# A change to a kernel

A Trainium2 kernel in raw Bass. Each change is traced through the code before it is run; then its result is given, and at the end why.

## The inputs

From the reference program:

~~~python
kernel_name = 'mk_decoder_postln_d1_seqx_r8_d43e91'
~~~

The reference program's inputs, by name, type and shape:

~~~text
x: float32 [8, 128, 256]
ctx_2048: float32 [8, 128, 256]
L0_attn_W: float32 [512, 256]
L0_attn_b: float32 [512]
L0_xattn_time_decay: float32 [256]
L0_xattn_time_first: float32 [256]
L0_ffn_W_up: float32 [1024, 256]
L0_ffn_b_up: float32 [1024]
L0_ffn_W_down: float32 [128, 1024]
L0_ffn_b_down: float32 [128]
L0_ffn_W_q: float32 [1024, 128]
L0_ffn_keys: float32 [8, 45, 2, 64]
L0_ffn_down_embed: float32 [2048, 128]
L0_ffn_up_embed: float32 [2048, 256]
~~~

## The kernel

This version passes the check below. Parts that the changes do not touch are left out, as marked.

~~~python
from contextlib import ExitStack
import concourse.bass as bass
from concourse import mybir
F32 = mybir.dt.float32
BF16 = mybir.dt.bfloat16
I32 = mybir.dt.int32
U32 = mybir.dt.uint32
ALU = mybir.AluOpType
# ... lines 9 to 14 stand in the diff
    T = out.shape[1]
    KC = D // P
    PAR = 2
    GT = PAR * T
    GROUPS = TOK // GT
    SEQ = KC * PAR
    CROSS = W_upT.shape[1]
    CC = CROSS // P
    QC = W_qT.shape[1] // P
    HH, DK, PH, NK = keys_T.shape
    HEADS = QC
    HALVES = 2
    K8 = 8
    SLOTS = HEADS * K8
    NB = 16
    NROW = P
    BANKP = 16
    NBANK = T // BANKP
    NQ = 4
    QP = T // NQ
    EPS = 1e-5
    NEG = -1e38
    half_rows = (slice(0, SLOTS), slice(SLOTS, 2 * SLOTS))
    assert 2 * SLOTS == P and PAR * NB * BANKP == 512 and D == 256
    with ExitStack() as ctx:
        def sb(name, shape, dt):
            return ctx.enter_context(nc.sbuf_tensor(name, shape, dt))
        def sem(name):
            return ctx.enter_context(nc.semaphore(name))
# ... lines 44 to 55 left out
        keys = sb("keys", [P, PH, HH * NK], F32)
        deT = sb("deT", [P, NROW, NB], F32)
        ue = sb("ue", [P, NB, D], F32)
        ident = sb("ident", [P, P], F32)
        mean_w = sb("mean_w", [P, P], F32)
        row_id = sb("row_id", [P, 1], F32)
# ... lines 62 to 67 stand in the diff
        xT = sb("xT", [P, KC, GT], F32)
        vT = sb("vT", [P, KC, GT], F32)
        gates = sb("gates", [P, SEQ, T], F32)
        y = sb("y", [P, KC, GT], F32)
        sq = sb("sq", [P, KC, GT], F32)
        x1 = sb("x1", [P, KC, GT], F32)
        W = KC * GT
        aa = sb("aa", [P, W + 1], F32)
        x2 = aa[:, 1:W + 1].rearrange("p (k t) -> p k t", k=KC)
        x2keep = sb("x2keep", [P, KC, GT], F32)
        rstd = sb("rstd", [P, GT], F32)
        scr = sb("scr", [P, 2 * CC * GT], F32)
        tanh_gv = scr[:, 0:2 * W]
# ... lines 81 to 90 left out
        h1 = scr[:, 0:CC * GT].rearrange("p (c t) -> p c t", c=CC)
        hz = scr[:, CC * GT:2 * CC * GT].rearrange("p (c t) -> p c t", c=CC)
        qT = hz
        hT = sb("hT", [P, GT], F32)
        NS = PAR * SLOTS
        sval = sb("sval", [P, PAR, HALVES, HEADS, K8], F32)
        sidx = sb("sidx", [P, PAR, HALVES, HEADS, K8], U32)
# ... lines 98 to 112 left out
        pT = sb("pT", [P, T], F32)
        oh_row = sb("oh_row", [P, T, P], BF16)
        oh_rowT = sb("oh_rowT", [P, 2, NROW, QP], BF16)
        oh_col = sb("oh_col", [P, NB, T], BF16)
# ... lines 117 to 123 stand in the diff
        w3 = sb("w3", [P, 3, T], BF16)
        wcol = sb("wcol", [P, 2, 3, PAR * NB, QP], BF16)
# ... lines 126 to 132 stand in the diff
        Z_hi = Z[:, :, :].bitcast(BF16).rearrange("p b (t e) -> p b t e", e=2)
        Zr_hi = Zr[:, :, :].bitcast(BF16).rearrange("p b (t e) -> p b t e", e=2)
        bank = [ctx.enter_context(nc.psum_tensor(f"bank{i}", [P, 512], F32)) for i in range(8)]
        ps_pair = (bank[1], bank[2])
        ps_out = (bank[0], bank[1])
        ps_ring = (bank[3], bank[4], bank[6], bank[7])
        ps_ln = bank[5]
# ... lines 140 to 142 left out
        s_const = sem("constants_ready")
# ... lines 144 to 149 left out
        s_exp_step = sem("expert_vector_step")
        s_y = sem("ln_input_ready")
        s_mean = sem("mean_ready")
        s_cen = sem("centred_ready")
        s_sq = sem("squares_ready")
        s_var = sem("variance_ready")
        s_ve = sem("variance_eps_ready")
        s_rstd = sem("rstd_ready")
        s_ln = sem("ln_ready")
# ... lines 159 to 164 left out
        s_up = sem("up_ready")
        s_act_h = sem("tanh_h_ready")
        s_h1 = sem("h1_ready")
# ... lines 168 to 171 left out
        s_sim = sem("sim_ready")
        s_simused = sem("sim_used")
# ... lines 174 to 176 left out
        s_abpT = sem("slots_transposed")
        s_slotT = sem("slots_stored")
        s_scr = sem("rows_in_dram")
        s_ib = sem("rows_broadcast")
        s_ohr = sem("onehot_row_ready")
        s_ohrT = sem("onehot_rowT_ready")
        s_z = sem("z_ready")
        s_zst = sem("z_stored")
        s_zr = sem("z_rest_ready")
        s_zl = sem("z_low_ready")
        s_keep = sem("x2_kept")
        s_g = sem("gathered_ready")
        s_gused = sem("gathered_used")
        s_m = sem("expert_input_ready")
        s_tw = sem("expert_tanh_ready")
        s_wcol = sem("weighted_cols_ready")
        s_a = sem("token_weights_ready")
        s_ast = sem("token_weights_stored")
        s_out = sem("out_ready")
        s_vo = sem("out_variance_ready")
# ... lines 197 to 204 stand in the diff
            sp.dma_start(ba[:, :], attn_b).then_inc(s_w[0], 16)
            sp.dma_start(decay[:, :], time_decay).then_inc(s_w[1], 16)
            sp.dma_start(first[:, :], time_first).then_inc(s_w[1], 16)
            sp.dma_start(bup[:, :], b_up).then_inc(s_w[1], 16)
            sp.dma_start(wup[:, :, :], W_upT.rearrange("(k p) d -> p k d", p=P)).then_inc(s_w[2], 16)
            sp.dma_start(wdn[:, :, :], W_downT.rearrange("(k p) d -> p k d", p=P)).then_inc(s_w[3], 16)
            sp.dma_start(bdn[:, :], b_down).then_inc(s_w[3], 16)
            sp.dma_start(wq[:, :], W_qT).then_inc(s_w[4], 16)
            sp.wait_ge(s_cst_pool, 2)
            for hh in range(HH):
                sp.dma_start(keys[hh * DK:(hh + 1) * DK, :, hh * NK:(hh + 1) * NK], keys_T[hh]).then_inc(s_w[4], 16)
# ... lines 216 to 238 stand in the diff
            nc.gpsimd.memset(aa[:, 0:1], 0.0)
            nc.gpsimd.memset(bb[:, 0:1], 0.0)
# ... lines 241 to 244 left out
            nc.gpsimd.iota(row_id[:, :], [[0, 1]], base=0, channel_multiplier=1, allow_small_or_imprecise_dtypes=True)
            nc.gpsimd.iota(iota8[:, :], [[1, K8]], base=0, channel_multiplier=0, allow_small_or_imprecise_dtypes=True)
            nc.gpsimd.iota(iota_a[:, :, :], [[1, NROW // 2], [0, QP]], base=0, channel_multiplier=0,
# ... lines 248 to 275 stand in the diff
            act.wait_ge(s_w[0], 32)
            nc.scalar.activation(w_neg[:, :], decay[:, :], ACT.Exp)
# ... lines 278 to 285 stand in the diff
                                         bias=ba_half[:, k:k + 1], scale=0.5)
                act.wait_ge(s_params, g * 2 + 2)
                for k in range(KC):
                    last = nc.scalar.activation(tanh_gv[:, W + k * GT:W + (k + 1) * GT],
# ... lines 290 to 336 stand in the diff
            def carry_wait():
                nc.vector.memset(spare[:, carriers[0]:carriers[0] + 1], 0.0)
                carriers[0] += 1
            def stepper(step_sem, per_group):
                count = [0]
                def step(g, ins, before_plain=False):
                    count[0] += 1
                    ins.then_inc(step_sem, 1)
                    dve.wait_ge(step_sem, g * per_group + count[0])
                    if before_plain:
                        carry_wait()
                def restart():
                    assert count[0] in (0, per_group), count[0]
# ... lines 350 to 383 stand in the diff
                    nc.vector.tensor_scalar(uk[:, c * GT:(c + 1) * GT], x1[:, c, :], first[:, c:c + 1], None, ALU.add)
                dve.wait_ge(s_pmax, g + 1)
                nc.vector.tensor_tensor(eb[:, W:2 * W], k, pmax[:, 1:W + 1], ALU.subtract)
                dve.wait_ge(s_pt, g + 1)
                for c in range(KC):
                    last = nc.vector.scalar_tensor_tensor(
                        eb[:, c * GT:(c + 1) * GT], pt[:, c * GT:(c + 1) * GT], w_neg[:, c:c + 1],
                        pmax[:, 1 + c * GT:1 + (c + 1) * GT], ALU.add, ALU.subtract)
                last.then_inc(s_ebx, 1)
                dve.wait_ge(s_ebx, g + 1)
# ... lines 394 to 404 stand in the diff
                mix_step(g, nc.vector.tensor_tensor(den, ea[:, 0:W], bb[:, 0:W], ALU.mult))
                nc.vector.tensor_tensor(num, num, uk, ALU.add)
                mix_step(g, nc.vector.tensor_tensor(den, den, ea[:, W:2 * W], ALU.add))
# ... lines 408 to 435 stand in the diff
                        sval[:, r, 0].unsqueeze(3).broadcast_to([P, HEADS, K8, K8]),
                        sval[:, r, 1].unsqueeze(2).broadcast_to([P, HEADS, K8, K8]), ALU.add)
                mix_step(g, last, True)
# ... lines 439 to 443 left out
                nc.vector.tensor_tensor(esc[:, :, :], sc2, sc2[:, :, 0:1].broadcast_to([P, PAR * HEADS, K8]),
                                        ALU.subtract).then_inc(s_top, 1)
# ... lines 446 to 452 left out
                for xy in range(2):
                    mix_step(g, nc.vector.tensor_tensor(pick, pij[:, xy, :].unsqueeze(2).broadcast_to([P, NS, K8]),
                                                    iota8[:, :].unsqueeze(1).broadcast_to([P, NS, K8]), ALU.is_equal))
                    for r in range(PAR):
                        pr = pick[:, r * SLOTS:(r + 1) * SLOTS, :].rearrange("p (h k) i -> p h k i", h=HEADS)
                        last = nc.vector.tensor_tensor(
                            pr, pr, sidx[:, r, xy].unsqueeze(2).broadcast_to([P, HEADS, K8, K8]), ALU.mult)
                    mix_step(g, last)
                    mix_step(g, nc.vector.tensor_reduce(ixy[:, xy, :], pick, AX_X, ALU.add))
                mix_step(g, nc.vector.scalar_tensor_tensor(flat[:, :], ixy[:, 0, :], float(NK), ixy[:, 1, :],
# ... lines 463 to 470 stand in the diff
                mix_step(g, nc.vector.tensor_reduce(esum[:, :], esc[:, :, :], AX_X, ALU.add))
                mix_step(g, nc.vector.reciprocal(esum[:, :], esum[:, :]))
                nc.vector.tensor_tensor(abp[:, 2, :].rearrange("p (s k) -> p s k", k=K8), esc[:, :, :],
# ... lines 474 to 489 stand in the diff
                        oh_col[:, :, n * QP:(n + 1) * QP],
# ... lines 491 to 518 stand in the diff
                exp_step(g, nc.vector.tensor_copy(w3[:, 0, :], wr[:, 0, :]))
# ... lines 520 to 546 stand in the diff
            dve.wait_ge(s_setup, 1)
# ... lines 548 to 669 stand in the diff
    import concourse.bacc as bacc
# ... lines 671 to 677 left out
    B, T, D = x.shape
# ... lines 679 to 703 left out
~~~

## The check

Each version is built for the chip and then run in the instruction-level simulator with its race detector on. The run must end, and the outputs must be finite and agree with the reference within bounds. A version can fail by a data race, a semaphore race, a deadlock, NaN or inf, wrong values, a read of memory that it has not written, or a refusal by the build. The simulator fills memory that was never written with NaN and refuses most reads of bytes that still belong to an earlier tile. The race detector takes semaphore waits and drains, with what follows from them, as order. Queue order serves between TensorE's matmuls and transposes, except in the row-tile case below; on another engine it does not order a compute instruction's write after an earlier compute instruction's read, whatever the distance. It also counts as data races, when nothing orders them, two engines on one PSUM bank and 32-partition quadrant, reads included; two matmuls from different row tiles of one tiling mode into one bank and quadrant; and two Pool instructions in which different Q7 cores both read or both write the same 16 partitions, the cores being counted from each operand's start partition. A wait on an engine's compute instruction covers its earlier compute instructions. Most reads of SBUF or PSUM bytes last written under another tensor's name are refused, padding included.

## Change 1, to the kernel above

~~~diff
--- before.py
+++ after.py
@@ -9,6 +9,43 @@
 ACT = mybir.ActivationFunctionType
 AX_X = mybir.AxisListType.X
 P = 128
+def seq(which, *names):
+    out = []
+    for n in names:
+        out.append((which, n) if isinstance(n, str) else (which, *n))
+    return out
+def rng(name, a, b):
+    return [(name, i) for i in range(a, b)]
+MIX = seq("m", "load", "attn", ("mean", 0), ("var", 0), "wkv1", "wkv2", "wkv3", ("mean", 1), ("var", 1),
+          *rng("up", 0, 4), "down", "query", ("sim", 0), ("best", 0), ("sim", 1), ("best", 1), "choose", "rows")
+def gat(a, b):
+    o = []
+    for i in range(a, b):
+        o += [("gather", i)]
+        if i:
+            o += [("gather_sum", i - 1)]
+    if b == 8:
+        o += [("gather_sum", 7)]
+    return o
+def spr(n):
+    return [("rowT", n)] * (n >= 2) + [("wcols", n), ("spread", 2 * n), ("spread", 2 * n + 1)]
+def zz():
+    o = []
+    for n in range(8):
+        o += [("z", n)]
+        if n % 2:
+            o += [("zrest", n // 2)]
+    return o
+EXP = seq("e", "keep", *zz(), "slots", "col", *rng("row", 0, 4), ("rowT", 0), ("rowT", 1), *gat(0, 8), "weigh",
+          *spr(0), *spr(1), *spr(2), *spr(3), ("outp", 0), ("outp", 1), ("finish", 0), ("finish", 1), "store")
+BODY = (seq("m", "load") + seq("e", "keep", *zz(), "slots") + seq("m", "attn") + seq("e", "col", ("row", 0), ("row", 1))
+        + seq("m", ("mean", 0)) + seq("e", *gat(0, 2), ("row", 2), ("row", 3)) + seq("m", ("var", 0))
+        + seq("e", *gat(2, 4)) + seq("m", "wkv1") + seq("e", *gat(4, 8)) + seq("m", "wkv2") + seq("e", "weigh", ("rowT", 0), ("wcols", 0), ("spread", 0), ("spread", 1))
+        + seq("m", "wkv3") + seq("e", ("rowT", 1), *spr(1)) + seq("m", ("mean", 1)) + seq("e", ("rowT", 2), ("wcols", 2))
+        + seq("m", ("var", 1)) + seq("e", ("spread", 4), ("spread", 5)) + seq("m", *rng("up", 0, 4))
+        + seq("e", *spr(3)) + seq("m", "down", "query") + seq("e", ("outp", 0))
+        + seq("m", ("sim", 0), ("sim", 1), ("best", 0)) + seq("e", ("outp", 1)) + seq("m", ("best", 1)) + seq("e", ("finish", 0), ("finish", 1), "store")
+        + seq("m", "choose", "rows"))
 def decoder_kernel(nc, xT_in, ctxT_in, attn_WT, attn_b, time_decay, time_first, W_upT, b_up, W_downT, b_down,
                    W_qT, keys_T, down_embed_T, up_embed, out, a_scratch):
     D, TOK = xT_in.shape
@@ -62,6 +99,7 @@
         iota_a = sb("iota_a", [P, NROW // 2, QP], BF16)
         iota8 = sb("iota8", [P, K8], F32)
         minus_half = sb("minus_half", [P, 1], F32)
+        eps = sb("eps", [P, 1], F32)
         start_pat = sb("start_pat", [P, SEQ, T], F32)
         decay_pat = sb("decay_pat", [P, SEQ, T], F32)
         warm = sb("warm", [P, 1], F32)
@@ -117,7 +155,7 @@
         Z = sb("Z", [P, NB, GT], F32)
         Zr = sb("Zr", [P, NB, GT], F32)
         A = Zr[:, :, :].rearrange("p b (r t) -> p r b t", r=PAR)
-        zsel = sb("zsel", [P, BANKP, NB], F32)
+        zsel = sb("zsel", [P, 2, BANKP, NB], F32)
         zs = sb("zs", [P, T], F32)
         tw = sb("tw", [P, T], F32)
         wr = sb("wr", [P, 2, T], F32)
@@ -126,7 +164,7 @@
         stats = sb("stats", [P, PAR, 6], F32)
         mv = sb("mv", [P, PAR, 2], F32)
         vo = sb("vo", [P, PAR], F32)
-        spare = sb("spare", [P, 16], F32)
+        spare = sb("spare", [P, 32], F32)
         ob = sb("ob", [P, PAR, D], F32)
         Zh = Z[:, :, :].bitcast(BF16).rearrange("p b (r t e) -> p t r b e", r=PAR, e=2)
         Zrh = Zr[:, :, :].bitcast(BF16).rearrange("p b (r t e) -> p t r b e", r=PAR, e=2)
@@ -197,8 +235,20 @@
         s_ro = sem("out_rstd_ready")
         s_ob = sem("out_normed")
         s_store = sem("out_stored")
+        BASE, DMA_BASE = 1, 16
+        primed = (s_keep, s_y, s_slotT, s_abpT, s_zst, s_g, s_a, s_ast, s_out, s_ob)
+        def emit(eng, pieces, restart=None):
+            def run(order, mix, exp):
+                for which, name, *arg in order:
+                    if name in pieces:
+                        pieces[name](mix if which == "m" else exp, *arg)
+                if restart:
+                    restart()
+            run(MIX, 0, None)
+            with eng.Fori(0, GROUPS - 1) as g:
+                run(BODY, g + 1, g)
+            run(EXP, None, GROUPS - 1)
         block = ctx.enter_context(nc.Block())
-        N_W = (3, 3, 2, 2, 2, 2)
         @block.sync
         def _(sp):
             sp.dma_start(wa[:, :, :], attn_WT.rearrange("(k p) d -> p k d", p=P)).then_inc(s_w[0], 16)
@@ -216,23 +266,30 @@
             sp.dma_start(deT[:, :, :].rearrange("p a b -> p (a b)"), down_embed_T).then_inc(s_w[5], 16)
             sp.dma_start(ue[:, :, :].rearrange("p b d -> p (b d)"),
                          up_embed.rearrange("(a b) d -> a (b d)", b=NB)).then_inc(s_w[5], 16)
-            with sp.Fori(0, GROUPS) as g:
+            def rows(g):
                 sp.wait_ge(s_abp, g + 1)
                 sp.dma_start(a_scratch[bass.ds(g, 1), :, :].rearrange("o t s -> t (o s)"), a16[:, :]).then_inc(s_scr, 16)
-                sp.wait_ge(s_g, g * NBANK)
+                sp.wait_ge(s_g, g * NBANK + BASE)
+                sp.wait_ge(s_store, g * 16 + DMA_BASE)
                 sp.wait_ge(s_scr, g * 16 + 16)
                 sp.dma_start(oh_row[:, :, :].rearrange("p t s -> p (t s)"),
                              a_scratch[bass.ds(g, 1), :, :].rearrange("o t s -> o (t s)").broadcast_to([P, T * P])
                              ).then_inc(s_ib, 16)
-                sp.wait_ge(s_ob, g * PAR + PAR)
+            def store(g):
+                sp.wait_ge(s_ob, g * PAR + PAR + BASE)
                 sp.dma_start(out.rearrange("(g r) t d -> g t r d", r=PAR)[bass.ds(g, 1)].rearrange("o t r d -> (o t) r d"),
                              ob[:, :, :]).then_inc(s_store, 16)
-            sp.wait_ge(s_store, 16 * GROUPS)
+            emit(sp, dict(rows=rows, store=store))
+            sp.wait_ge(s_store, 16 * GROUPS + DMA_BASE)
         @block.gpsimd
         def _(pool):
+            for s in primed:
+                pool.sem_inc(s, BASE)
+            pool.sem_inc(s_store, DMA_BASE)
             nc.gpsimd.memset(keys[:, :, :], 0.0).then_inc(s_cst_pool, 1)
             nc.gpsimd.memset(ident[:, :], 0.0).then_inc(s_cst_pool, 1)
             nc.gpsimd.memset(minus_half[:, :], -0.5)
+            nc.gpsimd.memset(eps[:, :], EPS)
             nc.gpsimd.memset(mean_w[:, :], 1.0 / D)
             nc.gpsimd.memset(wcol[:, :, :, :, :], 0.0)
             nc.gpsimd.memset(pmax[:, 0:1], 0.0)
@@ -248,28 +305,24 @@
                            allow_small_or_imprecise_dtypes=True)
             nc.gpsimd.affine_select(out=ident[:, :], in_=ident[:, :], compare_op=ALU.not_equal, fill=1.0,
                                     base=0, pattern=[[-1, P]], channel_multiplier=1).then_inc(s_const, 1)
-            with pool.Fori(0, GROUPS) as g:
-                pool.wait_ge(s_y, g * 2)
+            def load(g):
+                pool.wait_ge(s_y, g * 2 + BASE)
                 cols = bass.ds(g * GT, GT)
                 pool.dma_start(xT[:, :, :], xT_in.rearrange("(k p) t -> p k t", p=P)[:, :, cols]).then_inc(s_x, 16)
                 pool.dma_start(vT[:, :, :], ctxT_in.rearrange("(k p) t -> p k t", p=P)[:, :, cols]).then_inc(s_ctx, 16)
+            def wkv1(g):
                 pool.wait_ge(s_pmax, g + 1)
                 nc.gpsimd.tensor_tensor(pt[:, :], pmax[:, 0:W], start_pat[:, :, :].rearrange("p s t -> p (s t)"),
                                         ALU.add).then_inc(s_pt, 1)
-                for n in range(NQ):
-                    c = slice(n * NB // NQ, (n + 1) * NB // NQ)
-                    pool.wait_ge(s_zr, g * NQ + n + 1)
-                    nc.gpsimd.tensor_tensor(Z_hi[:, c, :, 0], Zr[:, c, :], Zr_hi[:, c, :, 1],
-                                            ALU.subtract).then_inc(s_zl, 1)
-                for r in range(PAR):
-                    pool.wait_ge(s_vo, g * PAR + r + 1)
-                    nc.gpsimd.tensor_tensor(vo[:, r:r + 1], vo[:, r:r + 1], minus_half[:, 0:1], ALU.pow).then_inc(s_ro, 1)
-        def act_norm(act, g, n):
-            d = (x1, x2)[n]
-            act.wait_ge(s_cen, g * 2 + n + 1)
-            nc.scalar.activation(sq[:, :, :], d[:, :, :], ACT.Square).then_inc(s_sq, 1)
-            act.wait_ge(s_ve, g * 2 + n + 1)
-            nc.scalar.activation(rstd[:, :], rstd[:, :], ACT.Sqrt).then_inc(s_rstd, 1)
+            def zrest(g, n):
+                c = slice(n * NB // NQ, (n + 1) * NB // NQ)
+                pool.wait_ge(s_zr, g * NQ + n + 1)
+                nc.gpsimd.tensor_tensor(Z_hi[:, c, :, 0], Zr[:, c, :], Zr_hi[:, c, :, 1],
+                                        ALU.subtract).then_inc(s_zl, 1)
+            def finish(g, r):
+                pool.wait_ge(s_vo, g * PAR + r + 1)
+                nc.gpsimd.tensor_tensor(vo[:, r:r + 1], vo[:, r:r + 1], minus_half[:, 0:1], ALU.pow).then_inc(s_ro, 1)
+            emit(pool, dict(load=load, wkv1=wkv1, zrest=zrest, finish=finish))
         @block.scalar
         def _(act):
             act.wait_ge(s_w[1], 48)
@@ -278,8 +331,9 @@
             nc.scalar.mul(ba_half[:, :], ba[:, :], 0.5)
             nc.scalar.mul(bup_half[:, :], bup[:, :], 0.5).then_inc(s_neg, 1)
             act.wait_ge(s_neg, 1)
+            act.wait_ge(s_const, 1)
             act.wait_ge(s_w[3], 32)
-            with act.Fori(0, GROUPS) as g:
+            def attn(g):
                 act.wait_ge(s_params, g * 2 + 1)
                 for k in range(KC):
                     nc.scalar.activation(tanh_gv[:, k * GT:(k + 1) * GT], ps_ring[0][:, k * GT:(k + 1) * GT], ACT.Tanh,
@@ -290,47 +344,60 @@
                                                 ps_ring[1][:, k * GT:(k + 1) * GT], ACT.Tanh,
                                                 bias=ba[:, KC + k:KC + k + 1])
                 last.then_inc(s_gv, 1)
-                act_norm(act, g, 0)
+            def mean(g, n):
+                act.wait_ge(s_cen, g * 2 + n + 1)
+                nc.scalar.activation(sq[:, :, :], (x1, x2)[n][:, :, :], ACT.Square).then_inc(s_sq, 1)
+            def var(g, n):
+                act.wait_ge(s_var, g * 2 + n + 1)
+                nc.scalar.activation(rstd[:, :], ps_ln[:, GT:2 * GT], ACT.Sqrt, bias=eps[:, 0:1]).then_inc(s_rstd, 1)
+            def wkv1(g):
                 act.wait_ge(s_ebx, g + 1)
                 nc.scalar.activation(eb, eb, ACT.Exp).then_inc(s_eb, 1)
                 act.wait_ge(s_eax, g + 1)
                 nc.scalar.activation(ea, ea, ACT.Exp).then_inc(s_ea, 1)
-                act_norm(act, g, 1)
+            def keep(g):
                 act.wait_ge(s_ln, g * 2 + 2)
-                act.wait_ge(s_out, g * PAR)
+                act.wait_ge(s_out, g * PAR + BASE)
                 nc.scalar.copy(x2keep[:, :, :], x2[:, :, :]).then_inc(s_keep, 1)
-                for c in range(CC):
-                    act.wait_ge(s_up, g * (CC // 2) + c // 2 + 1)
-                    ps = ps_ring[c // 2][:, (c % 2) * GT:(c % 2 + 1) * GT]
+            def up(g, j):
+                act.wait_ge(s_up, g * (CC // 2) + j + 1)
+                for c in (2 * j, 2 * j + 1):
+                    ps = ps_ring[j][:, (c % 2) * GT:(c % 2 + 1) * GT]
                     nc.scalar.activation(hz[:, c, :], ps, ACT.Identity, bias=bup_half[:, c:c + 1], scale=0.5)
                     last = nc.scalar.activation(h1[:, c, :], ps, ACT.Tanh, bias=bup_half[:, c:c + 1], scale=0.5)
-                    if c % 2:
-                        last.then_inc(s_act_h, 1)
+                last.then_inc(s_act_h, 1)
+            def down(g):
                 act.wait_ge(s_down, g + 1)
                 nc.scalar.activation(hT[:, :], ps_ln[:, 0:GT], ACT.Identity, bias=bdn[:, 0:1]).then_inc(s_h, 1)
+            def query(g):
                 for j in range(QC // 2):
                     act.wait_ge(s_q, g * (QC // 2) + j + 1)
                     nc.scalar.copy(qT[:, 2 * j:2 * j + 2, :].rearrange("p c t -> p (c t)"),
                                    ps_ring[j][:, :]).then_inc(s_qT, 1)
-                for n in range(NBANK):
-                    act.wait_ge(s_z, g * NBANK + n + 1)
-                    if n == 0:
-                        act.wait_ge(s_g, g * NBANK)
-                    nc.scalar.copy(Z[:, 2 * n:2 * n + 2, :].rearrange("p b t -> p (b t)"),
-                                   ps_ring[n % 4][:, :]).then_inc(s_zst, 1)
+            def z(g, n):
+                act.wait_ge(s_z, g * NBANK + n + 1)
+                if n == 0:
+                    act.wait_ge(s_g, g * NBANK + BASE)
+                nc.scalar.copy(Z[:, 2 * n:2 * n + 2, :].rearrange("p b t -> p (b t)"),
+                               ps_ring[n % 4][:, :]).then_inc(s_zst, 1)
+            def choose(g):
                 act.wait_ge(s_top, g + 1)
                 nc.scalar.activation(esc[:, :, :], esc[:, :, :], ACT.Exp).then_inc(s_esc, 1)
-                act.wait_ge(s_abpT, g + 1)
+            def slots(g):
+                act.wait_ge(s_abpT, g + 1 + BASE)
                 nc.scalar.copy(aT[:, :], ps_ln[:, 0:T])
                 nc.scalar.copy(bT[:, :], ps_ln[:, T:2 * T])
                 nc.scalar.copy(pT[:, :], ps_ln[:, 2 * T:3 * T]).then_inc(s_slotT, 1)
+            def weigh(g):
                 act.wait_ge(s_m, g + 1)
                 nc.scalar.activation(tw[:, :], zs[:, :], ACT.Tanh).then_inc(s_tw, 1)
-                for n in range(NBANK):
-                    act.wait_ge(s_a, g * NBANK + n + 1)
-                    nc.scalar.copy(A[:, :, :, n * BANKP:(n + 1) * BANKP].rearrange("p r b t -> p t r b"),
-                                   ps_pair[n % 2][:, :].rearrange("p (t r b) -> p t r b", t=BANKP, r=PAR)
-                                   ).then_inc(s_ast, 1)
+            def spread(g, n):
+                act.wait_ge(s_a, g * NBANK + n + 1 + BASE)
+                nc.scalar.copy(A[:, :, :, n * BANKP:(n + 1) * BANKP].rearrange("p r b t -> p t r b"),
+                               ps_pair[n % 2][:, :].rearrange("p (t r b) -> p t r b", t=BANKP, r=PAR)
+                               ).then_inc(s_ast, 1)
+            emit(act, dict(attn=attn, mean=mean, var=var, wkv1=wkv1, keep=keep, up=up, down=down, query=query, z=z,
+                           choose=choose, slots=slots, weigh=weigh, spread=spread))
         @block.vector
         def _(dve):
             carriers = [0]
@@ -350,34 +417,32 @@
                     count[0] = 0
                 return step, restart
             mix_step, mix_restart = stepper(s_mix_step, 27)
-            exp_step, exp_restart = stepper(s_exp_step, 18)
+            exp_step, exp_restart = stepper(s_exp_step, 11)
             def flat2(t):
                 return t[:, :, :].rearrange("p k t -> p (k t)")
-            def layer_norm(g, n):
-                d = (x1, x2)[n]
+            def mean(g, n):
                 dve.wait_ge(s_mean, g * 2 + n + 1)
-                nc.vector.tensor_tensor(d[:, :, :], y[:, :, :],
+                nc.vector.tensor_tensor((x1, x2)[n][:, :, :], y[:, :, :],
                                         ps_ln[:, 0:GT].unsqueeze(1).broadcast_to([P, KC, GT]),
                                         ALU.subtract).then_inc(s_cen, 1)
-                dve.wait_ge(s_var, g * 2 + n + 1)
-                mix_step(g, nc.vector.tensor_scalar(rstd[:, :], ps_ln[:, GT:2 * GT], EPS, None, ALU.add))
-                nc.vector.reciprocal(rstd[:, :], rstd[:, :]).then_inc(s_ve, 1)
+            def var(g, n):
+                d = (x1, x2)[n]
+                dve.wait_ge(s_cen, g * 2 + n + 1)
                 dve.wait_ge(s_rstd, g * 2 + n + 1)
-                dve.wait_ge(s_cen, g * 2 + n + 1)
+                mix_step(g, nc.vector.reciprocal(rstd[:, :], rstd[:, :]))
                 nc.vector.tensor_tensor(d[:, :, :], d[:, :, :], rstd[:, :].unsqueeze(1).broadcast_to([P, KC, GT]),
                                         ALU.mult).then_inc(s_ln, 1)
-                dve.wait_ge(s_ln, g * 2 + n + 1)
-            def mixer(g):
+            def attn(g):
                 dve.wait_ge(s_gv, g + 1)
                 mix_step(g, nc.vector.tensor_scalar(gates[:, :, 1:T],
-                                                tanh_gv[:, 0:W].rearrange("p (s t) -> p s t", t=T)[:, :, 1:T],
-                                                0.5, 0.5, ALU.mult, ALU.add))
+                                                    tanh_gv[:, 0:W].rearrange("p (s t) -> p s t", t=T)[:, :, 1:T],
+                                                    0.5, 0.5, ALU.mult, ALU.add))
                 mix_step(g, nc.vector.tensor_tensor_scan(flat2(y), gates[:, :, :].rearrange("p s t -> p (s t)"),
-                                                     tanh_gv[:, W:2 * W], 0.0, ALU.mult, ALU.add))
+                                                         tanh_gv[:, W:2 * W], 0.0, ALU.mult, ALU.add))
                 nc.vector.tensor_tensor(y[:, :, :], y[:, :, :], xT[:, :, :], ALU.add).then_inc(s_y, 1)
-                layer_norm(g, 0)
-            def wkv(g):
-                k = flat2(x1)
+            k = flat2(x1)
+            def wkv1(g):
+                dve.wait_ge(s_ln, g * 2 + 1)
                 nc.vector.tensor_tensor_scan(pmax[:, 1:W + 1], decay_pat[:, :, :].rearrange("p s t -> p (s t)"),
                                              k, 0.0, ALU.add, ALU.max).then_inc(s_pmax, 1)
                 for c in range(KC):
@@ -394,11 +459,14 @@
                 mix_step(g, nc.vector.tensor_tensor(q, pt[:, :], uk, ALU.max))
                 nc.vector.tensor_tensor(ea[:, 0:W], pt[:, :], q, ALU.subtract)
                 nc.vector.tensor_tensor(ea[:, W:2 * W], uk, q, ALU.subtract).then_inc(s_eax, 1)
+            def wkv2(g):
                 dve.wait_ge(s_eb, g + 1)
                 dve.wait_ge(s_ctx, g * 16 + 16)
                 mix_step(g, nc.vector.tensor_tensor(kv, eb[:, W:2 * W], flat2(vT), ALU.mult))
+                dve.wait_ge(s_keep, g + BASE)
                 nc.vector.tensor_tensor_scan(aa[:, 1:W + 1], eb[:, 0:W], kv, 0.0, ALU.mult, ALU.add)
                 nc.vector.tensor_tensor_scan(bb[:, 1:W + 1], eb[:, 0:W], eb[:, W:2 * W], 0.0, ALU.mult, ALU.add)
+            def wkv3(g):
                 dve.wait_ge(s_ea, g + 1)
                 mix_step(g, nc.vector.tensor_tensor(num, ea[:, W:2 * W], flat2(vT), ALU.mult))
                 nc.vector.tensor_tensor(uk, ea[:, 0:W], aa[:, 0:W], ALU.mult)
@@ -408,28 +476,26 @@
                 mix_step(g, nc.vector.reciprocal(den, den))
                 mix_step(g, nc.vector.tensor_tensor(num, num, den, ALU.mult))
                 nc.vector.tensor_tensor(flat2(y), num, k, ALU.add).then_inc(s_y, 1)
-                layer_norm(g, 1)
-            def ffn(g):
-                for j in range(CC // 2):
-                    dve.wait_ge(s_act_h, g * (CC // 2) + j + 1)
-                    c = slice(2 * j, 2 * j + 2)
-                    nc.vector.scalar_tensor_tensor(h1[:, c, :], h1[:, c, :], 1.0, hz[:, c, :],
-                                                   ALU.add, ALU.mult).then_inc(s_h1, 1)
+            def up(g, j):
+                dve.wait_ge(s_act_h, g * (CC // 2) + j + 1)
+                c = slice(2 * j, 2 * j + 2)
+                nc.vector.scalar_tensor_tensor(h1[:, c, :], h1[:, c, :], 1.0, hz[:, c, :],
+                                               ALU.add, ALU.mult).then_inc(s_h1, 1)
+            def halves_best(g, r):
+                dve.wait_ge(s_sim, g * PAR + r + 1)
+                carry_wait()
+                for hf in range(HALVES):
+                    ps = ps_ring[2 * r + hf]
+                    for h in range(HEADS):
+                        last = nc.vector.max(sval[:, r, hf, h, :], ps[:, h * NK:(h + 1) * NK])
+                mix_step(g, last, True)
+                for hf in range(HALVES):
+                    ps = ps_ring[2 * r + hf]
+                    for h in range(HEADS):
+                        last = nc.vector.max_index(sidx[:, r, hf, h, :], sval[:, r, hf, h, :],
+                                                   ps[:, h * NK:(h + 1) * NK])
+                last.then_inc(s_simused, 1)
             def choose(g):
-                for r in range(PAR):
-                    dve.wait_ge(s_sim, g * PAR + r + 1)
-                    carry_wait()
-                    for hf in range(HALVES):
-                        ps = ps_ring[2 * r + hf]
-                        for h in range(HEADS):
-                            last = nc.vector.max(sval[:, r, hf, h, :], ps[:, h * NK:(h + 1) * NK])
-                    mix_step(g, last, True)
-                    for hf in range(HALVES):
-                        ps = ps_ring[2 * r + hf]
-                        for h in range(HEADS):
-                            last = nc.vector.max_index(sidx[:, r, hf, h, :], sval[:, r, hf, h, :],
-                                                       ps[:, h * NK:(h + 1) * NK])
-                    last.then_inc(s_simused, 1)
                 for r in range(PAR):
                     last = nc.vector.tensor_tensor(
                         sums[:, r].rearrange("p h (i j) -> p h i j", i=K8),
@@ -463,8 +529,7 @@
                                                        ALU.mult, ALU.add))
                 nc.vector.tensor_scalar(ab_i[:, 0, :], flat[:, :], 4, None, ALU.arith_shift_right)
                 mix_step(g, nc.vector.tensor_scalar(ab_i[:, 1, :], flat[:, :], NB - 1, None, ALU.bitwise_and))
-                dve.wait_ge(s_scr, g * 16)
-                dve.wait_ge(s_abpT, g)
+                dve.wait_ge(s_abpT, g + BASE)
                 nc.vector.tensor_copy(a16[:, :], ab_i[:, 0, :])
                 nc.vector.tensor_copy(abp[:, 0:2, :], ab_i[:, :, :])
                 dve.wait_ge(s_esc, g + 1)
@@ -474,16 +539,16 @@
                                         esum[:, :].unsqueeze(2).broadcast_to([P, PAR * HEADS, K8]),
                                         ALU.mult).then_inc(s_abp, 1)
             def rowT(g, n):
-                dve.wait_ge(s_a, g * NBANK + max(n - 1, 0) * 2)
+                dve.wait_ge(s_a, g * NBANK + max(n - 1, 0) * 2 + BASE)
                 for hf, src in ((0, aT), (1, aT_hi)):
                     last = nc.vector.tensor_tensor(
                         oh_rowT[:, n % 2, hf * NROW // 2:(hf + 1) * NROW // 2, :],
                         src[:, n * QP:(n + 1) * QP].unsqueeze(1).broadcast_to([P, NROW // 2, QP]),
                         iota_a[:, :, :], ALU.is_equal)
                 last.then_inc(s_ohrT, 1)
-            def experts(g):
-                dve.wait_ge(s_slotT, g + 1)
-                dve.wait_ge(s_a, g * NBANK)
+            def col(g):
+                dve.wait_ge(s_slotT, g + 1 + BASE)
+                dve.wait_ge(s_a, g * NBANK + BASE)
                 nc.vector.tensor_scalar(aT_hi[:, :], aT[:, :], -float(NROW // 2), None, ALU.add)
                 for n in range(NQ):
                     last = nc.vector.tensor_tensor(
@@ -491,28 +556,30 @@
                         bT[:, n * QP:(n + 1) * QP].unsqueeze(1).broadcast_to([P, NB, QP]),
                         iota_a[:, 0:NB, :], ALU.is_equal)
                 exp_step(g, last)
-                dve.wait_ge(s_out, g * PAR)
-                for n in range(NQ):
-                    c = slice(n * NB // NQ, (n + 1) * NB // NQ)
-                    dve.wait_ge(s_zst, g * NBANK + 2 * n + 2)
-                    nc.vector.tensor_tensor(Zr[:, c, :], Z[:, c, :], Z_hi[:, c, :, 1],
-                                            ALU.subtract).then_inc(s_zr, 1)
+            def zrest(g, n):
+                if n == 0:
+                    dve.wait_ge(s_out, g * PAR + BASE)
+                c = slice(n * NB // NQ, (n + 1) * NB // NQ)
+                dve.wait_ge(s_zst, g * NBANK + 2 * n + 2 + BASE)
+                nc.vector.tensor_tensor(Zr[:, c, :], Z[:, c, :], Z_hi[:, c, :, 1], ALU.subtract).then_inc(s_zr, 1)
+            def row(g, n):
                 dve.wait_ge(s_ib, g * 16 + 16)
-                for n in range(NQ):
-                    o = oh_row[:, n * QP:(n + 1) * QP, :]
-                    nc.vector.tensor_scalar(o, o, row_id[:, 0:1], None, ALU.is_equal).then_inc(s_ohr, 1)
-                rowT(g, 0)
-                rowT(g, 1)
-                for n in range(NBANK):
-                    dve.wait_ge(s_g, g * NBANK + n + 1)
-                    ps = ps_pair[n % 2][:, :].rearrange("p (t r b) -> p t r b", t=BANKP, r=PAR)
-                    for r, rows in enumerate(half_rows):
-                        last = nc.vector.tensor_tensor(
-                            zsel[rows, :, :], ps[rows, :, r, :],
-                            oh_col[rows, :, n * BANKP:(n + 1) * BANKP].rearrange("p b t -> p t b"), ALU.mult)
-                    last.then_inc(s_gused, 1)
-                    dve.wait_ge(s_gused, g * NBANK + n + 1)
-                    exp_step(g, nc.vector.tensor_reduce(zs[:, n * BANKP:(n + 1) * BANKP], zsel[:, :, :], AX_X, ALU.add))
+                o = oh_row[:, n * QP:(n + 1) * QP, :]
+                nc.vector.tensor_scalar(o, o, row_id[:, 0:1], None, ALU.is_equal).then_inc(s_ohr, 1)
+            def gather(g, n):
+                dve.wait_ge(s_g, g * NBANK + n + 1 + BASE)
+                ps = ps_pair[n % 2][:, :].rearrange("p (t r b) -> p t r b", t=BANKP, r=PAR)
+                for r, rows in enumerate(half_rows):
+                    last = nc.vector.tensor_tensor(
+                        zsel[rows, n % 2, :, :], ps[rows, :, r, :],
+                        oh_col[rows, :, n * BANKP:(n + 1) * BANKP].rearrange("p b t -> p t b"), ALU.mult)
+                last.then_inc(s_gused, 1)
+            def gather_sum(g, n):
+                dve.wait_ge(s_gused, g * NBANK + n + 1)
+                last = nc.vector.tensor_reduce(zs[:, n * BANKP:(n + 1) * BANKP], zsel[:, n % 2, :, :], AX_X, ALU.add)
+                if n == NBANK - 1:
+                    exp_step(g, last)
+            def weigh(g):
                 nc.vector.scalar_tensor_tensor(zs[:, :], zs[:, :], 0.5, pT[:, :], ALU.mult, ALU.mult).then_inc(s_m, 1)
                 dve.wait_ge(s_tw, g + 1)
                 exp_step(g, nc.vector.scalar_tensor_tensor(wr[:, 0, :], tw[:, :], 1.0, zs[:, :], ALU.add, ALU.mult))
@@ -520,27 +587,24 @@
                 exp_step(g, nc.vector.tensor_tensor(wr[:, 1, :], wr[:, 0, :], w3[:, 0, :], ALU.subtract))
                 exp_step(g, nc.vector.tensor_copy(w3[:, 1, :], wr[:, 1, :]))
                 exp_step(g, nc.vector.tensor_tensor(w3[:, 2, :], wr[:, 1, :], w3[:, 1, :], ALU.subtract))
-                for n in range(NQ):
-                    if n >= 2:
-                        rowT(g, n)
-                    for i in range(3):
-                        for r, rows in enumerate(half_rows):
-                            last = nc.vector.tensor_tensor(
-                                wcol[rows, n % 2, i, r * NB:(r + 1) * NB, :], oh_col[rows, :, n * QP:(n + 1) * QP],
-                                w3[rows, i, n * QP:(n + 1) * QP].unsqueeze(1).broadcast_to([SLOTS, NB, QP]),
-                                ALU.mult)
-                    last.then_inc(s_wcol, 1)
-            def finish(g):
-                for r in range(PAR):
-                    dve.wait_ge(s_out, g * PAR + r + 1)
-                    ps = ps_out[r][:, 0:D]
-                    exp_step(g, nc.vector.bn_stats(stats[:, r, :], ps), True)
-                    exp_step(g, nc.vector.bn_aggr(mv[:, r, :], stats[:, r, :]))
-                    nc.vector.tensor_scalar(vo[:, r:r + 1], mv[:, r, 1:2], EPS, None, ALU.add).then_inc(s_vo, 1)
-                    dve.wait_ge(s_ro, g * PAR + r + 1)
-                    dve.wait_ge(s_store, g * 16)
-                    nc.vector.tensor_scalar(ob[:, r, :], ps, mv[:, r, 0:1], vo[:, r:r + 1],
-                                            ALU.subtract, ALU.mult).then_inc(s_ob, 1)
+            def wcols(g, n):
+                dve.wait_ge(s_a, g * NBANK + max(n - 1, 0) * 2 + BASE)
+                for i in range(3):
+                    for r, rows in enumerate(half_rows):
+                        last = nc.vector.tensor_tensor(
+                            wcol[rows, n % 2, i, r * NB:(r + 1) * NB, :], oh_col[rows, :, n * QP:(n + 1) * QP],
+                            w3[rows, i, n * QP:(n + 1) * QP].unsqueeze(1).broadcast_to([SLOTS, NB, QP]),
+                            ALU.mult)
+                last.then_inc(s_wcol, 1)
+            def finish(g, r):
+                dve.wait_ge(s_out, g * PAR + r + 1 + BASE)
+                ps = ps_out[r][:, 0:D]
+                exp_step(g, nc.vector.bn_stats(stats[:, r, :], ps), True)
+                exp_step(g, nc.vector.bn_aggr(mv[:, r, :], stats[:, r, :]))
+                nc.vector.tensor_scalar(vo[:, r:r + 1], mv[:, r, 1:2], EPS, None, ALU.add).then_inc(s_vo, 1)
+                dve.wait_ge(s_ro, g * PAR + r + 1)
+                nc.vector.tensor_scalar(ob[:, r, :], ps, mv[:, r, 0:1], vo[:, r:r + 1],
+                                        ALU.subtract, ALU.mult).then_inc(s_ob, 1)
             dve.wait_ge(s_const, 1)
             dve.wait_ge(s_neg, 1)
             nc.vector.tensor_scalar(w_neg[:, :], w_neg[:, :], -1.0, None, ALU.mult).then_inc(s_setup, 1)
@@ -548,122 +612,126 @@
             for c in range(KC):
                 sl = slice(c * PAR, (c + 1) * PAR)
                 nc.vector.tensor_scalar(decay_pat[:, sl, :], start_pat[:, sl, :], w_neg[:, c:c + 1], None, ALU.add)
-            with dve.Fori(0, GROUPS) as g:
+            def restart():
                 mix_restart()
                 exp_restart()
-                mixer(g)
-                wkv(g)
-                ffn(g)
-                choose(g)
-                experts(g)
-                finish(g)
-            mix_restart()
-            exp_restart()
+            emit(dve, dict(attn=attn, mean=mean, var=var, wkv1=wkv1, wkv2=wkv2, wkv3=wkv3, up=up, best=halves_best,
+                           choose=choose, rowT=rowT, col=col, zrest=zrest, row=row, gather=gather,
+                           gather_sum=gather_sum, weigh=weigh, wcols=wcols, finish=finish), restart)
         @block.tensor
         def _(pe):
             def mm(out_, lhsT, rhs, start, stop):
                 return nc.tensor.matmul(out_, lhsT, rhs, start=start, stop=stop)
-            def stats_sums(g, n):
-                pe.wait_ge(s_y, g * 2 + n + 1)
-                for k in range(KC):
-                    last = mm(ps_ln[:, 0:GT], mean_w[:, :], y[:, k, :], k == 0, k == KC - 1)
-                last.then_inc(s_mean, 1)
-                pe.wait_ge(s_sq, g * 2 + n + 1)
-                for k in range(KC):
-                    last = mm(ps_ln[:, GT:2 * GT], mean_w[:, :], sq[:, k, :], k == 0, k == KC - 1)
-                last.then_inc(s_var, 1)
             pe.wait_ge(s_const, 1)
             pe.wait_ge(s_w[0], 32)
             pe.wait_ge(s_w[2], 16)
             pe.wait_ge(s_w[3], 32)
             pe.wait_ge(s_w[4], 48)
             pe.wait_ge(s_w[5], 32)
-            with pe.Fori(0, GROUPS) as g:
+            def attn(g):
                 pe.wait_ge(s_x, g * 16 + 16)
-                pe.wait_ge(s_zst, g * NBANK)
+                pe.wait_ge(s_zst, g * NBANK + BASE)
                 for d in range(2 * KC):
                     for k in range(KC):
                         last = mm(ps_ring[d // KC][:, (d % KC) * GT:(d % KC + 1) * GT],
                                   wa[:, k, d * P:(d + 1) * P], xT[:, k, :], k == 0, k == KC - 1)
                     if d % KC == KC - 1:
                         last.then_inc(s_params, 1)
-                pe.wait_ge(s_slotT, g)
-                stats_sums(g, 0)
-                stats_sums(g, 1)
+            def mean(g, n):
+                pe.wait_ge(s_slotT, g + BASE)
+                pe.wait_ge(s_y, g * 2 + n + 1 + BASE)
+                for k in range(KC):
+                    last = mm(ps_ln[:, 0:GT], mean_w[:, :], y[:, k, :], k == 0, k == KC - 1)
+                last.then_inc(s_mean, 1)
+            def var(g, n):
+                pe.wait_ge(s_sq, g * 2 + n + 1)
+                for k in range(KC):
+                    last = mm(ps_ln[:, GT:2 * GT], mean_w[:, :], sq[:, k, :], k == 0, k == KC - 1)
+                last.then_inc(s_var, 1)
+            def up(g, j):
                 pe.wait_ge(s_ln, g * 2 + 2)
-                for c in range(CC):
+                for c in (2 * j, 2 * j + 1):
                     for k in range(KC):
-                        last = mm(ps_ring[c // 2][:, (c % 2) * GT:(c % 2 + 1) * GT],
+                        last = mm(ps_ring[j][:, (c % 2) * GT:(c % 2 + 1) * GT],
                                   wup[:, k, c * P:(c + 1) * P], x2[:, k, :], k == 0, k == KC - 1)
-                    if c % 2:
-                        last.then_inc(s_up, 1)
+                last.then_inc(s_up, 1)
+            def down(g):
                 for c in range(CC):
                     if c % 2 == 0:
                         pe.wait_ge(s_h1, g * (CC // 2) + c // 2 + 1)
                     last = mm(ps_ln[:, 0:GT], wdn[:, c, :], h1[:, c, :], c == 0, c == CC - 1)
                 last.then_inc(s_down, 1)
+            def query(g):
                 pe.wait_ge(s_h, g + 1)
                 for c in range(QC):
                     last = mm(ps_ring[c // 2][:, (c % 2) * GT:(c % 2 + 1) * GT],
                               wq[:, c * P:(c + 1) * P], hT[:, :], True, True)
                     if c % 2:
                         last.then_inc(s_q, 1)
+            def sim(g, r):
                 pe.wait_ge(s_qT, g * (QC // 2) + QC // 2)
-                for r in range(PAR):
-                    for c in range(QC):
-                        hf, hp = c // (QC // 2), c % (QC // 2)
-                        last = mm(ps_ring[2 * r + hf][:, hp * HH * NK:(hp + 1) * HH * NK],
-                                  qT[:, c, r * T:(r + 1) * T], keys[:, c, :], True, True)
-                    last.then_inc(s_sim, 1)
-                for n in range(NBANK):
-                    if n == 0:
-                        pe.wait_ge(s_simused, g * PAR + PAR)
-                    if n >= 4:
-                        pe.wait_ge(s_zst, g * NBANK + n - 3)
-                    for j in range(2):
-                        last = mm(ps_ring[n % 4][:, j * GT:(j + 1) * GT], deT[:, :, 2 * n + j], hT[:, :], True, True)
-                    last.then_inc(s_z, 1)
+                for c in range(QC):
+                    hf, hp = c // (QC // 2), c % (QC // 2)
+                    last = mm(ps_ring[2 * r + hf][:, hp * HH * NK:(hp + 1) * HH * NK],
+                              qT[:, c, r * T:(r + 1) * T], keys[:, c, :], True, True)
+                last.then_inc(s_sim, 1)
+            def z(g, n):
+                if n == 0:
+                    pe.wait_ge(s_simused, g * PAR + PAR)
+                if n >= 4:
+                    pe.wait_ge(s_zst, g * NBANK + n - 3 + BASE)
+                for j in range(2):
+                    last = mm(ps_ring[n % 4][:, j * GT:(j + 1) * GT], deT[:, :, 2 * n + j], hT[:, :], True, True)
+                last.then_inc(s_z, 1)
+            def slots(g):
                 pe.wait_ge(s_abp, g + 1)
                 for i in range(3):
                     last = nc.tensor.transpose(ps_ln[:, i * T:(i + 1) * T], abp[:, i, :], ident[:, :])
                 last.then_inc(s_abpT, 1)
-                pe.wait_ge(s_zl, g * NQ + NQ)
-                pe.wait_ge(s_ast, g * NBANK)
-                pe.wait_ge(s_ob, g * PAR)
-                for n in range(NBANK):
-                    if n % 2 == 0:
-                        pe.wait_ge(s_ohr, g * NQ + n // 2 + 1)
-                    if n >= 2:
-                        pe.wait_ge(s_gused, g * NBANK + n - 1)
-                    for i in range(BANKP):
-                        t = n * BANKP + i
-                        o = ps_pair[n % 2][:, i * PAR * NB:(i + 1) * PAR * NB].rearrange("p (r b) -> p r b", r=PAR)
-                        mm(o, oh_row[:, t, :], Zh[:, t, :, :, 1], True, False)
-                        mm(o, oh_row[:, t, :], Zrh[:, t, :, :, 1], False, False)
-                        last = mm(o, oh_row[:, t, :], Zh[:, t, :, :, 0], False, True)
-                    last.then_inc(s_g, 1)
-                pe.wait_ge(s_gused, g * NBANK + NBANK)
-                for n in range(NBANK):
-                    if n % 2 == 0:
-                        pe.wait_ge(s_ohrT, g * NQ + n // 2 + 1)
-                        pe.wait_ge(s_wcol, g * NQ + n // 2 + 1)
-                    if n >= 2:
-                        pe.wait_ge(s_ast, g * NBANK + n - 1)
-                    for i in range(BANKP):
-                        t = n * BANKP + i
-                        for part in range(3):
-                            last = mm(ps_pair[n % 2][:, i * PAR * NB:(i + 1) * PAR * NB],
-                                      oh_rowT[:, (t // QP) % 2, :, t % QP], wcol[:, (t // QP) % 2, part, :, t % QP], part == 0, part == 2)
-                    last.then_inc(s_a, 1)
-                pe.wait_ge(s_ast, g * NBANK + NBANK)
-                pe.wait_ge(s_keep, g + 1)
-                for r in range(PAR):
-                    for b in range(NB):
-                        mm(ps_out[r][:, 0:D], A[:, r, b, :], ue[:, b, :], b == 0, False)
-                    for k in range(KC):
-                        last = mm(ps_out[r][:, k * P:(k + 1) * P], x2keep[:, k, r * T:(r + 1) * T],
-                                  ident[:, :], False, k == KC - 1)
-                    last.then_inc(s_out, 1)
+            def gather(g, n):
+                if n == 0:
+                    pe.wait_ge(s_zl, g * NQ + NQ)
+                    pe.wait_ge(s_ast, g * NBANK + BASE)
+                    pe.wait_ge(s_ob, g * PAR + BASE)
+                if n % 2 == 0:
+                    pe.wait_ge(s_ohr, g * NQ + n // 2 + 1)
+                if n >= 2:
+                    pe.wait_ge(s_gused, g * NBANK + n - 1)
+                for i in range(BANKP):
+                    t = n * BANKP + i
+                    o = ps_pair[n % 2][:, i * PAR * NB:(i + 1) * PAR * NB].rearrange("p (r b) -> p r b", r=PAR)
+                    mm(o, oh_row[:, t, :], Zh[:, t, :, :, 1], True, False)
+                    mm(o, oh_row[:, t, :], Zrh[:, t, :, :, 1], False, False)
+                    last = mm(o, oh_row[:, t, :], Zh[:, t, :, :, 0], False, True)
+                last.then_inc(s_g, 1)
+            def spread(g, n):
+                if n == 0:
+                    pe.wait_ge(s_gused, g * NBANK + NBANK)
+                if n % 2 == 0:
+                    pe.wait_ge(s_ohrT, g * NQ + n // 2 + 1)
+                    pe.wait_ge(s_wcol, g * NQ + n // 2 + 1)
+                if n >= 2:
+                    pe.wait_ge(s_ast, g * NBANK + n - 1 + BASE)
+                for i in range(BANKP):
+                    t = n * BANKP + i
+                    for part in range(3):
+                        last = mm(ps_pair[n % 2][:, i * PAR * NB:(i + 1) * PAR * NB],
+                                  oh_rowT[:, (t // QP) % 2, :, t % QP], wcol[:, (t // QP) % 2, part, :, t % QP],
+                                  part == 0, part == 2)
+                last.then_inc(s_a, 1)
+            def outp(g, r):
+                if r == 0:
+                    pe.wait_ge(s_ast, g * NBANK + NBANK + BASE)
+                    pe.wait_ge(s_keep, g + 1 + BASE)
+                    pe.wait_ge(s_ob, g * PAR + BASE)
+                for b in range(NB):
+                    mm(ps_out[r][:, 0:D], A[:, r, b, :], ue[:, b, :], b == 0, False)
+                for k in range(KC):
+                    last = mm(ps_out[r][:, k * P:(k + 1) * P], x2keep[:, k, r * T:(r + 1) * T],
+                              ident[:, :], False, k == KC - 1)
+                last.then_inc(s_out, 1)
+            emit(pe, dict(attn=attn, mean=mean, var=var, up=up, down=down, query=query, sim=sim, z=z, slots=slots,
+                          gather=gather, spread=spread, outp=outp))
 def kernel(x, ctx_2048, L0_attn_W, L0_attn_b, L0_xattn_time_decay, L0_xattn_time_first, L0_ffn_W_up, L0_ffn_b_up,
            L0_ffn_W_down, L0_ffn_b_down, L0_ffn_W_q, L0_ffn_keys, L0_ffn_down_embed, L0_ffn_up_embed):
     import numpy as np
~~~

### Trace

1. The diff, hunk by hunk.
- Helper lists `MIX`, `EXP`, `BODY`: each group becomes a mixer half and an expert half, and the halves of groups g+1 and g are interleaved.
- `eps` [P,1] is new; `zsel` gains a leading 2; `spare` grows from 16 to 32 columns.
- `emit` runs MIX for group 0, a Fori of GROUPS-1 bodies, then EXP. Ten semaphores are primed with 1, `s_store` with 16.
- SP: `rows` and `store` are split, and a wait on `s_store` moves into `rows`.
- Pool: priming, eps memset, `load`, `wkv1`, `zrest`, `finish`.
- ACT: Sqrt now reads `ps_ln` (bank 5) with bias eps; the rest is cut into pieces.
- DVE: `exp_step` goes from 18 to 11 per group; `mean`/`var` are split; waits on `s_scr`, `s_store` and `s_ln` go; `gather` and `gather_sum` are separated.
- PE: cut into pieces, with BASE on the primed waits.

2. Sizes. `SLOTS` = 64, so HEADS = 8 and QC = 8. NB*BANKP*PAR = 512, T = 128 (`oh_row` is indexed by NBANK*16 tokens, and `nc.vector` slices T by NQ with two banks per quarter), NBANK = 8, GT = 256. `zsel` grows by 1 KiB per partition and the total cannot be formed.

3. Can two increments meet a primed wait? `pool.sem_inc(s, BASE)` stands before Pool's `load`, and every engine increment of a primed semaphore follows `s_x` or later work. For g=0 the waits are for 1, which only priming supplies. Each wait on `s_keep, s_y, s_slotT, s_abpT, s_zst, s_g, s_a, s_ast, s_out, s_ob` carries BASE. The Trainium skill's DMA page asks that a DMA semaphore be 0 at first DMA use, while `s_store` starts at 16. With the sum 16 + 16*GROUPS, the thresholds still name whole stores; a residual risk only.

4. Step counts. exp: `col` 1, `gather_sum(7)` 1, `weigh` 5, `finish` 2*2 = 4, total 11. The constant agrees; the old 18 had 8 reduces, now 1. mix: each norm had one step (the eps add) and has one now (the reciprocal), so 27 stays. Carriers are emitted for MIX, BODY and EXP, twice the old single body, and 32 is twice 16.

5. Dropped waits on DMA. `a16` is rewritten in `choose(g+1)`. Earlier in the body `row(g)` waits `s_ib`, whose DMA was issued after `sp.wait_ge(s_scr, g * 16 + 16)`: ordered. `ob` is rewritten in `finish(g+1)`; `rows(g+1)` waited `s_store` >= (g+1)*16+16, i.e. store g landed, before the `s_ib` DMA that `row(g+1)` waits for. Closed.

6. `eps`: the Pool memset precedes the affine_select that increments `s_const`, and ACT gained `act.wait_ge(s_const, 1)`. Written and ordered. ACT may read PSUM with an SBUF bias.

7. Bank 5. PE `mean(g+1,0)` waits `s_slotT` >= g+1+1, after ACT's slot copies of g. ACT's Sqrt read precedes DVE's `s_rstd` wait, which precedes the `s_y` or `s_ln` that PE needs for its next write. PE's `var` write waits `s_sq`, behind `s_cen`, so DVE's read of the mean is over. `rstd` is rewritten by ACT only after the next `s_cen`, behind the multiply. Closed.

8. Ring banks. `z(g,0)` waits `s_simused` 2g+2; `attn(g+1)` waits all eight `s_zst`; `up` waits `s_ln`, behind ACT's tanh; `query` waits `s_h`; `sim` waits all `s_qT`. Banks 0-2: `outp` waits all eight `s_ast`, and the next `gather(0)` waits `s_ob`. Closed.

9. Buffers across the interleave. `aa`: `wkv2(g+1)` waits `s_keep` >= g+1+1, so `keep(g)` has read x2. `hT`: ACT `down(g+1)` waits `s_down`, an increment behind PE's `z(g)`. `scr`: ACT `attn(g+1)` follows its `slots(g)` wait, behind DVE's `choose(g)`. `aT_hi` and `oh_col`: `col(g)` waits `s_a` >= 8g+1, so the earlier spreads and the DVE builds feeding them are done. What else lies in the omitted allocations is unseen.

10. `zsel`. The old code waited after each reduce: `exp_step(g, nc.vector.tensor_reduce(...))`. Now `gather(n)` writes `zsel[rows, n % 2, :, :]` and `gather_sum(n)` reads `zsel[:, n % 2, :, :]`. `gat` gives the order gather 0, gather 1, sum 0, gather 2, sum 1, gather 3, sum 2, and so on. Does any wait put the read of sum n-2 before the write of gather n?
- The only increment on a reduce is `if n == NBANK - 1: exp_step(g, last)`, so sums 0 to 6 signal nothing.
- `gather(3)` begins with `dve.wait_ge(s_g, g * NBANK + 3 + 1 + BASE)`. PE's `gather(3)` waits `pe.wait_ge(s_gused, g * NBANK + n - 1)` = 8g+2, which is DVE's gather 1. That stands before sum 1 on the queue. Even the newest `s_gused` before sum 1 is gather 2's, also earlier than sum 1.
- Sum 1 (reads slot 1) and gather 3 (writes slot 1) are adjacent on DVE, with only that wait between. Nothing covers sum 1's completion.

11. Do the interleaved mixer pieces help? In BODY, `var(0)` stands between sum 0 and gather 2, and its `mix_step` waits on a later DVE instruction, so that pair is covered. Gather 4 against sum 2 is covered by `wkv1`. Gather 3 against sum 1 lies inside `gat(2, 4)`, with no mixer piece between. Inside `gat(4, 8)`, gathers 5, 6 and 7 follow sums 3, 4 and 5 likewise. In the final `EXP`, gathers 2 to 7 have no cover at all.

12. Would DVE queue order serve? By the check, queue order outside TensorE does not order a compute instruction's write after an earlier compute instruction's read, whatever the distance. The double buffer moves the reuse by one gather but supplies no wait. The Trainium skill's VectorE page calls the DRAIN a start-to-start gap, not a visibility fence. The old wait was what ordered this reuse. It is a race on SBUF bytes of `zsel`.

13. Remaining places. The RAW into each sum is ordered by `dve.wait_ge(s_gused, g * NBANK + n + 1)`; `zs` in `weigh` is ordered by sum 7's step. Deadlock: PE order z, slots, attn, mean 0, gather 0-1 meets DVE order zrest, attn, col, row 0-1, mean 0, gather 0-1. Gather 4 needs row 2, issued before it. SP's `store(g)` precedes `rows(g+1)`, and `finish` precedes `choose`. No cycle appears.

14. Weighing. The unordered write-after-read on `zsel` exists in every run of the gathers, first at gather 3 after sum 1 in the body, or gather 2 after sum 0 in the tail. The primed `s_store` is weaker and would be a lesser doubt. The values would probably still come out right, so the forecast is a data race report.

Verdict before the run: it fails with a data race (chance of passing: 8 in 100).

### Result

The version failed with a data race.

~~~text
RaceCondition: Single-core race (core 0)
WRITE(zsel) without proper synchronization with prior op READ(zsel) which is DVE instruction #185, but this WRITE is only synchronized with DVE instructions through #181.
Prior Instruction I-774 : DVE TensorReduce wait:S[gathered_used]>=R[DVE_tmp_747] out=[dt.float32@zs_set+16:[[128, 128], [1, 16]]] in=[dt.float32@zsel_set+256:[[512, 128], [16, 16], [1, 16]]] op=AluOpType.add axis=AxisListType.X 
Current Instruction I-776 : DVE TensorTensor wait:S[gathered_ready]>=R[DVE_tmp_691] out=[dt.float32@zsel_set+256:[[512, 64], [1, 256]]] in=[dt.float32@bank2_set:[[512, 64], [32, 16], [1, 16]], dt.bfloat16@oh_col_set+48:[[2048, 64], [1, 16], [128, 16]]] op=AluOpType.mult 
~~~

## Trying a fix

Steps 10 and 11 found this. The read, DVE #185 into `zs_set+16` from `zsel_set+256`, is sum 1; the write with `oh_col_set+48` and `bank2_set` is gather 3, ordered only through #181. Every sum needs a completed step before its slot is reused, including those in the tail.

~~~diff
--- before.py
+++ after.py
@@ -418,5 +418,5 @@
                 return step, restart
             mix_step, mix_restart = stepper(s_mix_step, 27)
-            exp_step, exp_restart = stepper(s_exp_step, 11)
+            exp_step, exp_restart = stepper(s_exp_step, 18)
             def flat2(t):
                 return t[:, :, :].rearrange("p k t -> p (k t)")
@@ -577,7 +577,5 @@
             def gather_sum(g, n):
                 dve.wait_ge(s_gused, g * NBANK + n + 1)
-                last = nc.vector.tensor_reduce(zs[:, n * BANKP:(n + 1) * BANKP], zsel[:, n % 2, :, :], AX_X, ALU.add)
-                if n == NBANK - 1:
-                    exp_step(g, last)
+                exp_step(g, nc.vector.tensor_reduce(zs[:, n * BANKP:(n + 1) * BANKP], zsel[:, n % 2, :, :], AX_X, ALU.add))
             def weigh(g):
                 nc.vector.scalar_tensor_tensor(zs[:, :], zs[:, :], 0.5, pT[:, :], ALU.mult, ALU.mult).then_inc(s_m, 1)
~~~

Each sum now completes before the next DVE piece, so gather n follows the read in sum n-2 in both the body and `EXP`. The count is 1 for `col`, 8 sums, 5 in `weigh` and 4 in `finish`, which gives 18. No space is added, and the waits concern only earlier DVE work, so no cycle arises. The remaining risk is a second fault in the interleave or in left-out aliases, reached only past this race. Chance of passing: 84 in 100.

The patched version passed the check.

The run confirms that a completion wait after every reduce removes the race, and that 18 steps is the right count; the patched version was not run on a chip. The patch cures the fault and keeps the two slots. It orders slightly more than the reuse needs: sum 6 completes before sum 7, and sum 0 before `("row", 2)`, though no slot reuse needs either. The printed code shows no other place to mend.

## Why change 1 failed

The check's stated rule decides: DVE queue order does not order a compute instruction's write after an earlier compute instruction's read, whatever the distance. Before the change `exp_step` waited after each reduce, so the next multiply into the single `zsel` slot always came after a completed read. The repair is a real completion wait.

Chip harm is unclear (not run): the Trainium skill's VectorE page measures stale same-engine read-after-write, which is a different order from a later write against an earlier read.

The trace in hindsight. The forecast was right, and by the real cause. Steps 10 to 12 decided it. Step 11 also explains why gather 2 against sum 0 was not reported in the body: `var` waits in between.

Step 1 is false in saying that DVE's waits on `s_ln` go: the one after the first norm moves to `dve.wait_ge(s_ln, g * 2 + 1)` in `wkv1`, and only the one after the second norm is dropped.

Step 3 is false where it says "For g=0 the waits are for 1": only the waits on the previous group's use are. `pe.wait_ge(s_y, g * 2 + n + 1 + BASE)` asks for 2 at g=0, n=0, and DVE's `gather(0, 0)` asks for 2 on `s_g`.

The doubt about `s_store` starting at 16 is settled for the simulator only: the patched version still has that priming. Its pass also bears out the remaining closures of steps 4 to 9 and 13 there, including the omitted allocations that step 9 left open.

To carry over. When a buffer that one engine other than TensorE both reads and rewrites goes from one slot to two and the per-use wait is removed, find for each rewrite a wait that covers the read two uses earlier; a wait routed through the producer may reach only an older instruction.
